# A change to a kernel

A Trainium2 kernel in raw Bass. Each change is traced through the code before it is run; then its result is given, and at the end why.

## The inputs

From the reference program:

~~~python
kernel_name = 'mk_vit_tower_d1_tok_img512_r4_8607b3'
~~~

The reference program's inputs, by name, type and shape:

~~~text
x: float32 [128, 3, 64, 64]
L0_tok_w: float32 [128, 768]
L0_tok_b: float32 [128]
L0_attn_qkv_w: float32 [384, 128]
L0_attn_proj_w: float32 [128, 128]
L0_attn_proj_b: float32 [128]
L0_ffn_router_w: float32 [128, 8]
L0_ffn_router_b: float32 [8]
L0_ffn_Wi: float32 [8, 128, 512]
L0_ffn_Wh: float32 [8, 128, 512]
L0_ffn_b: float32 [8, 512]
L0_ffn_Wo: float32 [8, 128, 128]
L0_ffn_bo: float32 [8, 128]
~~~

## The kernel

This version passes the check below. Parts that the changes do not touch are left out, as marked.

~~~python
from contextlib import ExitStack
import concourse.bass as bass
from concourse import mybir
ALU = mybir.AluOpType
ACT = mybir.ActivationFunctionType
AX_X = mybir.AxisListType.X
F32 = mybir.dt.float32
F16 = mybir.dt.float16
I32 = mybir.dt.int32
P = 128
IMAGES = 128
PATCHES = 16
TOKENS = IMAGES * PATCHES
KCH = 6
HEADS, DH = 8, 16
EXPERTS, TOPK = 8, 2
GATES = 4 * P
ROW_TILES = 4
SUPER = ROW_TILES * P
NSUPER = TOKENS // SUPER
TILES = NSUPER * ROW_TILES
STREAMS = 2
ROUNDS = NSUPER // STREAMS
LN_EPS = 1e-5
RSQRT_GUESS = float(0x5F3759DF)
NEWTON = 3
BIG = 3.0e38
TINY = 2.0 ** -100
W_TOP = 1024.0
EXPONENT = 0x7F800000
TWICE_BIAS = float(254 << 23)
IN_HI, IN_LO, HID_HI, HID_LO = range(4)
SEQ = EXPERTS * TOPK * PATCHES
HALF = SEQ // 2
UNROLL = P // PATCHES
BODIES = IMAGES // UNROLL
C_IDENT = 0
C_BAND = 128
C_OWN = 160
C_RANK = 166
C_COLS = 174
def vit_moe_lstm_kernel(nc, patches, tok_w, tok_b, qkv_w, proj_w, proj_b, router_w, router_b,
                        w_in, w_hid, gate_b, w_out, out_b, consts, out):
    with ExitStack() as ctx:
        def sb(name, shape, dt=F32):
            return ctx.enter_context(nc.sbuf_tensor(name, shape, dt))
        def sem(name):
            return ctx.enter_context(nc.semaphore(name))
        quads = [ctx.enter_context(nc.psum_tensor(f"quad{z}", [P, 4, 512], F32)) for z in range(2)]
# ... lines 50 to 62 left out
        stage = sb("stage", [P, 3, GATES])
        big = sb("big", [P, 2, GATES])
        scl = sb("scl", [P, 10])
# ... lines 66 to 77 left out
        B = []
        for flat in (work[:, :], mix[:, :, :].rearrange("p e n -> p (e n)")):
# ... lines 80 to 84 left out
            for name in ("h1", "xn", "vt"):
                one[name + "_f"] = one[name]
                one[name] = one[name].rearrange("p (t c) -> p t c", c=P)
            one["ax"] = one["kx"]
            one["kx"] = one["kx"].rearrange("p (h n) -> p h n", h=2)
            B.append(one)
        st = sb("st", [P, STREAMS, 8, 32])
        sti = sb("sti", [P, STREAMS, ROW_TILES], I32)
        bn = sb("bn", [P, STREAMS, ROW_TILES, 6])
        lg = sb("lg", [P, 6, TILES, EXPERTS])
        rt = sb("rt", [P, 8, TILES])
        ck = sb("ck", [P, TILES, 4 * EXPERTS])
        maskT = big[:, :, :].rearrange("p a n -> p (a n)").bitcast(F16)
        xm = sb("xm", [P, 2, 2, SEQ], F16)
        h16 = sb("h16", [P, 2, 2, SEQ], F16)
        hs = sb("hs", [P, 2, SEQ])
        gt = work[:, 0:12 * P].rearrange("p (g n) -> p g n", g=2)
        prod = work[:, 12 * P:16 * P].rearrange("p (g n) -> p g n", g=2)
        thc = sb("thc", [P, 2, P])
        hc = sb("hc", [P, SEQ])
        mst = sb("mst", [P, 2, 2 * SEQ], F16)
        yT = work[:, 24 * P:25 * P]
        cst_s = work[:, 4 * SUPER:4 * SUPER + 4 * SEQ].rearrange("p (h n) -> p h n", h=2)
        scr_c = nc.dram_tensor("scr_c", [IMAGES, 16, PATCHES], F32).ap()
        scr_m = nc.dram_tensor("scr_m", [IMAGES, 16, PATCHES], F16).ap()
        names = """const_in w_small_in w_out_in stage_in stage_free diff_ready top_ready prep_done w_ready
            xT_ready zeroed xm_ready ones_ready passed dve_done tok_w_in routed gap_ready gexp_ready ck_ready yT_psum yT_ready y_psum y_ready y_out""".split()
        S = {n: sem(n) for n in names}
        names = """patches_in patches_first embedded hT_ready h1_tr h1_ready xn_ready xn_tr xnT_ready qkv_ready q_copied v_copied
            kx_ready scores_ready split_ready shifted exp_ready axT_ready heads_ready oT_ready proj_ready h2_ready
            xn2_ready xn2_tr xn2T_ready xT_hi xT_lo router_ready ck_tr ckT_ready
            gates_ready ifg_ready o_ready c_ready tr_ready thc_ready h_ready hid_ready low_ready hc_done mixed m_in c_in prod_ready
            scr_stored""".split()
        pair = {n: [sem(f"{n}{z}") for z in range(2)] for n in names}
        block = ctx.enter_context(nc.Block())
        patches_v = patches.rearrange("(c p) n -> p c n", p=P)
        out_v = out.rearrange("(t p) c -> p t c", p=P)
        @block.sync
        def _(sp):
            def load_patches(z, i):
                tokens = bass.ds((i * STREAMS + z) * SUPER, SUPER)
                for chunks, arrived in ((slice(0, KCH // 2), "patches_first"), (slice(KCH // 2, KCH), "patches_in")):
                    sp.dma_start(B[z]["pt"][:, chunks, :], patches_v[:, chunks, tokens]
                                 ).then_inc(pair[arrived][z], 16)
            sp.dma_start(tokw[:, :, :], tok_w.rearrange("(c p) n -> p c n", p=P)).then_inc(S["tok_w_in"], 16)
            load_patches(0, 0)
            sp.dma_start(tokb[:, :], tok_b).then_inc(S["w_small_in"], 16)
            sp.dma_start(cst[:, :], consts).then_inc(S["const_in"], 16)
            load_patches(1, 0)
            sp.dma_start(qkvw[:, :, :], qkv_w.rearrange("p (t n) -> p t n", t=3)).then_inc(S["w_small_in"], 16)
            sp.dma_start(projw[:, :], proj_w).then_inc(S["w_small_in"], 16)
            sp.dma_start(projb[:, :], proj_b.partition_broadcast(P)).then_inc(S["w_small_in"], 16)
            sp.dma_start(rw_sb[:, :], router_w).then_inc(S["w_small_in"], 16)
            sp.dma_start(rb_sb[:, :], router_b.partition_broadcast(P)).then_inc(S["w_small_in"], 16)
            def load_expert(e):
                for dst, src in ((stage[1:P, 0, :], w_in[bass.ds(e, 1), 1:P, :]),
                                 (stage[0:1, 0, :], gate_b[bass.ds(e, 1), :].unsqueeze(1)),
                                 (stage[:, 1, :], w_hid[bass.ds(e, 1), :, :])):
                    sp.dma_start(dst, src.rearrange("e p n -> (e p) n")).then_inc(S["stage_in"], 16)
                sp.dma_start(stage[1:P, 2, :], w_in[bass.ds(e, 1), 0, :].rearrange("e n -> (e n)")
                             .partition_broadcast(P - 1)).then_inc(S["stage_in"], 16)
            load_expert(0)
            sp.dma_start(wo[:, :, :], w_out.rearrange("e p n -> p e n")).then_inc(S["w_out_in"], 16)
            sp.dma_start(bo2[:, :], out_b).then_inc(S["w_out_in"], 16)
            for z in range(STREAMS):
                sp.wait_ge(pair["embedded"][z], 1)
                load_patches(z, 1)
            with sp.Fori(0, EXPERTS - 1) as e:
                sp.wait_ge(S["stage_free"], e + 1)
                sp.sem_inc(S["passed"])
                load_expert(e + 1)
            def load_masks(n, half):
                src = scr_m[bass.ds(2 * n, 2), :, :].rearrange("s k b -> (s k b)")
                sp.dma_start(mst[1:P, half, :], src.partition_broadcast(P - 1)).then_inc(pair["m_in"][half], 16)
            def load_weights(n, half):
                src = scr_c[bass.ds(2 * n, 2), :, :].rearrange("s k b -> (s k b)")
                sp.dma_start(cst_s[:, half, :], src.partition_broadcast(P)).then_inc(pair["c_in"][half], 16)
            def store_tile(t, n):
                sp.wait_ge(S["y_ready"], n)
                sp.sem_inc(S["passed"])
                sp.dma_start(out_v[:, bass.ds(t, 1), :], h2[:, bass.ds(t, 1), :]).then_inc(S["y_out"], 16)
            def store_routing(n):
                z, window = n % STREAMS, slice(n * SUPER, (n + 1) * SUPER)
                sp.wait_ge(pair["ckT_ready"][z], n // STREAMS + 1)
                for scr, src in ((scr_m, maskT[16:32, window]), (scr_c, ckT[0:16, window])):
                    sp.dma_start(scr[bass.ds(n * 32, 32), :, :].rearrange("s k b -> k s b"),
                                 src.rearrange("k (s b) -> k s b", b=PATCHES)).then_inc(pair["scr_stored"][z], 16)
            store_routing(0)
            store_routing(1)
# ... lines 174 to 180 left out
            for z in range(STREAMS):
                sp.wait_ge(pair["scr_stored"][z], 32 * ROUNDS)
            def steps(j, first, last):
                for u in range(0, UNROLL, 4):
                    if last and u == UNROLL - 4:
# ... lines 186 to 206 left out
        def _(pe):
            def tiles(z, bank):
                return [quads[z][:, bank, t * P:(t + 1) * P] for t in range(ROW_TILES)]
            def turn_rows(z, bank, rows, ready):
                for t in range(ROW_TILES):
                    m = pe.transpose(tiles(z, bank)[t], rows[t], ident)
                m.then_inc(pair[ready][z], 1)
            def embed(z, i):
                for c in range(KCH):
                    if c % (KCH // 2) == 0:
                        pe.wait_ge(pair["patches_in" if c else "patches_first"][z], (i + 1) * 16)
                    m = pe.matmul(quads[z][:, 0, :], tokw[:, c, :], B[z]["pt"][:, c, :],
                                  start=c == 0, stop=c == KCH - 1)
                m.then_inc(pair["embedded"][z], 1)
            pe.wait_ge(S["tok_w_in"], 16)
            for z in range(STREAMS):
                embed(z, 0)
            pe.wait_ge(S["w_small_in"], 16 * 6)
            pe.wait_ge(S["const_in"], 16)
            def attention(i, last):
                for z in range(STREAMS):
                    pe.wait_ge(pair["hT_ready"][z], i + 1)
# ... lines 229 to 232 left out
                for z in range(STREAMS):
# ... lines 234 to 237 left out
                    for t in range(ROW_TILES):
                        m = pe.matmul(tiles(z, 3)[t], xnT[:, t * P:(t + 1) * P], qkvw[:, 2, :], start=True, stop=True)
                    m.then_inc(pair["qkv_ready"][z], 1)
                for z in range(STREAMS):
                    qT, kx = B[z]["qT"], B[z]["kx"]
                    pe.wait_ge(pair["q_copied"][z], i + 1)
                    pe.wait_ge(pair["v_copied"][z], i + 1)
                    pe.wait_ge(pair["kx_ready"][z], i + 1)
                    pe.sem_inc(S["passed"])
                    for t in range(ROW_TILES):
                        for c in range(4):
                            for j in range(4):
                                tok = slice(t * P + 32 * j, t * P + 32 * j + 32)
                                m = pe.matmul(quads[z][32 * j:32 * j + 32, c, t * 64:(t + 1) * 64],
                                              qT[32 * c:32 * c + 32, tok], kx[32 * c:32 * c + 32, :, tok],
                                              start=True, stop=True)
                    m.then_inc(pair["scores_ready"][z], 1)
                if not last:
                    for z in range(STREAMS):
                        pe.wait_ge(pair["split_ready"][z], i + 1)
                        embed(z, i + 1)
                for z in range(STREAMS):
                    vt, axT = B[z]["vt"], B[z]["axT"].rearrange("p (r q) -> p r q", q=32)
                    if not last:
                        pe.wait_ge(pair["hT_ready"][z], i + 2)
                    pe.wait_ge(pair["axT_ready"][z], i + 1)
                    pe.sem_inc(S["passed"])
                    for t in range(ROW_TILES):
                        for j in range(4):
                            for c in range(4):
                                b0 = c * 8 + t * 2
                                m = pe.matmul(quads[z][32 * c:32 * c + 32, j, t * 64:(t + 1) * 64],
                                              vt[32 * j:32 * j + 32, t, 32 * c:32 * c + 32],
                                              axT[32 * j:32 * j + 32, b0:b0 + 2, :], start=True, stop=True)
                    m.then_inc(pair["heads_ready"][z], 1)
                for z in range(STREAMS):
                    pe.wait_ge(pair["oT_ready"][z], i + 1)
                    for t in range(ROW_TILES):
                        m = pe.matmul(tiles(z, 0)[t], B[z]["oT"][:, t * P:(t + 1) * P], projw[:, :],
                                      start=True, stop=True)
                    m.then_inc(pair["proj_ready"][z], 1)
                for z in range(STREAMS):
                    pe.wait_ge(pair["xn2_ready"][z], i + 1)
# ... lines 281 to 296 left out
            def gates(g, par):
                return gate_bank[g][par]
            def from_inputs(g, s, par, passes=range(3)):
                pe.wait_ge(S["xm_ready"], s + 1)
                for n in passes:
                    part, w = ((0, IN_HI), (0, IN_LO), (1, IN_HI))[n]
                    for q in range(4):
                        e = 4 * g + q
                        pe.matmul(gates(g, par)[32 * q:32 * q + 32], xm[:, par, part, 32 * e:32 * e + 32],
                                  w16[:, e, w, :], start=n == 0, stop=False)
# ... lines 307 to 319 left out
            def turn(g, s):
                pe.wait_ge(pair["o_ready"][g], s + 1)
                pe.transpose(turned[g][:, 0:P], gt[:, g, 3 * P:4 * P], ident)
                pe.wait_ge(pair["c_ready"][g], s + 1)
                pe.transpose(turned[g][:, P:2 * P], gt[:, g, 4 * P:5 * P], ident).then_inc(pair["tr_ready"][g], 1)
            pe.wait_ge(S["w_ready"], 1)
            pe.wait_ge(S["zeroed"], 1)
            for z in range(STREAMS):
# ... lines 328 to 331 left out
            def output(t, operands):
                tokens = bass.ds(t * P, P)
                for n in operands:
                    if n == 0:
                        pe.wait_ge(S["yT_ready"], t + 1)
                        for g in range(2):
                            pe.wait_ge(pair["mixed"][g], t * UNROLL + (UNROLL + 1))
                        pe.matmul(yT_bank, bo2[:, :], ckT[0:2 * EXPERTS, tokens], start=True, stop=False)
                    else:
                        m = pe.matmul(yT_bank, wo[:, n - 1, :], mix[:, n - 1, tokens], start=False, stop=n == EXPERTS)
                if EXPERTS in operands:
                    m.then_inc(S["yT_psum"], 1)
            def turn_output(t):
                pe.wait_ge(S["yT_ready"], t + 2)
                pe.wait_ge(S["y_ready"], t + 1)
                pe.transpose(y_bank, yT, ident).then_inc(S["y_psum"], 1)
            OUTPUT_AT = [(0, 1), (2,), (3,), (4,), (5,), (6,), (7, 8), ()]
            def steps(j, first, last):
                for u in range(UNROLL):
                    s, par = j * UNROLL + u, u % 2
# ... lines 352 to 375 left out
        def _(act):
            def copy(z, i, after, dst, bank, ready):
                act.wait_ge(pair[after][z], i + 1)
                act.activation(dst, quads[z][:, bank, :], ACT.Copy).then_inc(pair[ready][z], 1)
            def own_head(z, dst, src, n, scale=C_OWN):
                return act.activation(dst, src, ACT.Identity, scale=cst[:, scale + n:scale + n + 1])
            act.wait_ge(S["w_small_in"], 16 * 6)
            act.wait_ge(S["const_in"], 16)
            def embedding(z, i):
                act.wait_ge(pair["embedded"][z], i + 1)
                act.activation(B[z]["hT"], quads[z][:, 0, :], ACT.Identity, bias=tokb[:, 0:1]
                               ).then_inc(pair["hT_ready"][z], 1)
            for z in range(STREAMS):
                embedding(z, 0)
            def attention(i, last):
                for z in range(STREAMS):
                    copy(z, i, "h1_tr", B[z]["h1_f"], 1, "h1_ready")
                for z in range(STREAMS):
                    copy(z, i, "xn_tr", B[z]["xnT"], 2, "xnT_ready")
                for z in range(STREAMS):
                    act.wait_ge(pair["qkv_ready"][z], i + 1)
                    own_head(z, B[z]["kx"][:, 0, :], quads[z][:, 1, :], 0)
                    own_head(z, B[z]["kx"][:, 1, :], quads[z][:, 1, :], 1).then_inc(pair["kx_ready"][z], 1)
                    copy(z, i, "qkv_ready", B[z]["qT"], 0, "q_copied")
                    copy(z, i, "qkv_ready", B[z]["vt_f"], 3, "v_copied")
                for z in range(STREAMS):
                    act.wait_ge(pair["scores_ready"][z], i + 1)
                    s_all = quads[z][:, :, 0:256].rearrange("p c (r i k) -> p c r i k", i=2, k=PATCHES)
                    for n, dst in enumerate(("s_b", "s_e")):
                        ins = own_head(z, B[z][dst].rearrange("p (c r k) -> p c r k", c=4, k=PATCHES),
                                       s_all[:, :, :, n, :], n + 2)
                    ins.then_inc(pair["split_ready"][z], 1)
                for w in range(2):
                    for z in range(STREAMS):
                        act.wait_ge(pair["shifted"][z], i * 2 + (w + 1))
                        act.activation(B[z]["s_e"], B[z]["s_b"], ACT.Exp).then_inc(pair["exp_ready"][z], 1)
                    if not last:
                        embedding(w, i + 1)
                for z in range(STREAMS):
                    act.wait_ge(pair["h2_ready"][z], i + 1)
                    act.activation(h2[:, bass.ds((i * STREAMS + z) * ROW_TILES, ROW_TILES), :], B[z]["h1"], ACT.Copy)
                    copy(z, i, "xn2_tr", B[z]["xnT"], 1, "xn2T_ready")
                    act.wait_ge(pair["xn2T_ready"][z], i + 1)
                    act.activation(xT[:, 0, bass.ds((i * STREAMS + z) * SUPER, SUPER)], B[z]["xnT"], ACT.Copy
                                   ).then_inc(pair["xT_hi"][z], 1)
            with act.Fori(0, ROUNDS - 1) as i:
                attention(i, False)
            attention(ROUNDS - 1, True)
            act.wait_ge(S["gap_ready"], 1)
            act.activation(rt[:, 7, :], rt[:, 6, :], ACT.Exp).then_inc(S["gexp_ready"], 1)
            for n in range(NSUPER):
                z, bank, window = n % STREAMS, 2 + n // STREAMS, slice(n * SUPER, (n + 1) * SUPER)
                act.wait_ge(pair["ck_tr"][z], n // STREAMS + 1)
                act.activation(maskT[0:32, window], quads[z][0:32, bank, :], ACT.Copy)
                act.activation(ckT[:, window], quads[z][0:32, bank, :], ACT.Copy).then_inc(pair["ckT_ready"][z], 1)
            def gate_tanh(g, s, par, gates, ready):
                if ready == "ifg_ready":
                    act.wait_ge(pair["gates_ready"][g], s + 1)
                act.activation(gt[:, g, gates], gate_bank[g][par][:, gates], ACT.Tanh, scale=unscale[:, g:g + 1]
                               ).then_inc(pair[ready][g], 1)
            def cell_tanh(g, s):
                act.wait_ge(pair["tr_ready"][g], s + 1)
                act.activation(thc[:, g, :], turned[g][:, P:2 * P], ACT.Tanh, scale=0.5
                               ).then_inc(pair["thc_ready"][g], 1)
            IFG, O = slice(0, 3 * P), slice(3 * P, 4 * P)
            act.wait_ge(S["w_ready"], 1)
            gate_tanh(0, 0, 0, IFG, "ifg_ready")
            def copy_output(t):
                act.wait_ge(S["yT_psum"], t + 1)
                act.activation(yT, yT_bank, ACT.Copy).then_inc(S["yT_ready"], 1)
            def steps(j, first, last):
                for u in range(UNROLL):
                    s, par = j * UNROLL + u, u % 2
                    gate_tanh(0, s, par, O, "o_ready")
                    if u == UNROLL - 1 and not first:
                        copy_output(j - 1)
                    gate_tanh(1, s, par, IFG, "ifg_ready")
                    cell_tanh(0, s)
                    gate_tanh(1, s, par, O, "o_ready")
                    cell_tanh(1, s)
                    if not (last and u == UNROLL - 1):
                        gate_tanh(0, s + 1, 1 - par, IFG, "ifg_ready")
            steps(0, True, False)
            with act.Fori(1, BODIES - 1) as j:
                steps(j, False, False)
            steps(BODIES - 1, False, True)
            copy_output(BODIES - 1)
        @block.vector
        def _(dve):
            LINKS = 130
            dve.wait_ge(S["const_in"], 16)
            dve.wait_ge(S["w_small_in"], 16 * 6)
            def attention(i, last):
                count, last = [0], [None, None]
                def both(op, after=None, times=(1, 1), ready=None):
                    for z in range(STREAMS):
                        if last[z] is not None:
                            done, per_round, n = last[z]
                            dve.wait_ge(done, i * per_round + n)
                        if after is not None:
                            dve.wait_ge(pair[after][z], i * times[0] + times[1])
                        ins = op(z)
                        if ready is not None:
                            last[z] = (pair[ready][z], times[0], times[1])
                            ins.then_inc(pair[ready][z], 1)
                        else:
                            count[0] += 1
                            last[z] = (S["dve_done"], LINKS, count[0])
                            ins.then_inc(S["dve_done"], 1)
                def joint(op, waits=True):
                    if waits:
                        done, per_round, n = last[1]
                        dve.wait_ge(done, i * per_round + n)
                    count[0] += 1
                    last[0] = last[1] = (S["dve_done"], LINKS, count[0])
                    op().then_inc(S["dve_done"], 1)
                def tt(out, a, b, op):
                    return dve.tensor_tensor(out, a, b, op)
                def ts(out, a, s1, s2, op0, op1=None):
                    if op1 is None:
                        return dve.tensor_scalar(out, a, s1, None, op0)
                    return dve.tensor_scalar(out, a, s1, s2, op0, op1)
                def stt(out, a, s1, b, op0, op1):
                    return dve.scalar_tensor_tensor(out=out, in0=a, scalar=s1, in1=b, op0=op0, op1=op1)
                def small(z, n, width=ROW_TILES):
                    return st[:, z, n, 0:width]
                def layernorm(src, after, ready):
                    for t in range(ROW_TILES):
                        both(lambda z: dve.bn_stats(bn[:, z, t, :], B[z][src][:, t, :]), after if t == 0 else None)
                    even, odd, m2 = bn[:, :, :, 1], bn[:, :, :, 4], (bn[:, :, :, 2], bn[:, :, :, 5])
                    total, delta, var, y, t = (st[:, :, n, 0:ROW_TILES] for n in (0, 1, 3, 4, 5))
                    joint(lambda: tt(delta, even, odd, ALU.subtract))
                    joint(lambda: tt(var, *m2, ALU.add), False)
                    joint(lambda: tt(total, even, odd, ALU.add), False)
                    joint(lambda: stt(delta, delta, 0.25 * P, delta, ALU.mult, ALU.mult))
                    joint(lambda: ts(total, total, 0.5, None, ALU.mult), False)
                    joint(lambda: tt(var, delta, var, ALU.add))
                    joint(lambda: ts(var, var, 1.0 / P, LN_EPS, ALU.mult, ALU.add))
                    joint(lambda: ts(sti[:, :, :], var.bitcast(I32), 1, None, ALU.logical_shift_right))
                    joint(lambda: ts(y.bitcast(I32), sti[:, :, :], -1.0, RSQRT_GUESS, ALU.mult, ALU.add))
                    for _ in range(NEWTON):
                        joint(lambda: stt(t, y, -0.5, y, ALU.mult, ALU.mult))
                        joint(lambda: tt(t, t, var, ALU.mult))
                        joint(lambda: stt(y, t, 1.5, y, ALU.add, ALU.mult))
                    for t in range(ROW_TILES):
                        both(lambda z: ts(B[z]["xn"][:, t, :], B[z][src][:, t, :], st[:, z, 0, t:t + 1],
                                          st[:, z, 4, t:t + 1], ALU.subtract, ALU.mult),
                             ready=ready if t == ROW_TILES - 1 else None)
                def keys(a):
                    return a.rearrange("p (r k) -> p r k", k=PATCHES)
                def per_row(z, n):
                    return small(z, n, 32).unsqueeze(2).to_broadcast([P, 32, PATCHES])
                def own_col(n):
                    return cst[:, C_OWN + n:C_OWN + n + 1]
                def weights_top(n):
                    dve.wait_ge(S["diff_ready"], i * 4 + (n + 1))
                    power, minus_inverse = scl[:, 0:1], scl[:, 1:2]
                    chain = (lambda: stt(big[:, :, :], stage[:, 0:2, :], -1.0, stage[:, 0:2, :], ALU.mult, ALU.max),
                             lambda: dve.tensor_reduce(scl[:, 8:9], big[:, :, :].rearrange("p a n -> p (a n)"), AX_X, ALU.max),
                             lambda: ts(scl[:, 8:9], scl[:, 8:9], TINY, None, ALU.max),
                             lambda: ts(power.bitcast(I32), scl[:, 8:9].bitcast(I32), EXPONENT, None,
                                        ALU.bitwise_and),
                             lambda: ts(scl[:, 8:9].bitcast(I32), power.bitcast(I32), -1.0, TWICE_BIAS, ALU.mult,
                                        ALU.add),
                             lambda: ts(minus_inverse, scl[:, 8:9], -1.0, None, ALU.mult))
                    for m, op in enumerate(chain):
                        if m < len(chain) - 1:
                            count[0] += 1
                            op().then_inc(S["dve_done"], 1)
                            dve.wait_ge(S["dve_done"], i * LINKS + count[0])
                        else:
                            op().then_inc(S["top_ready"], 1)
                layernorm("h1", "h1_ready", "xn_ready")
                weights_top(0)
                both(lambda z: tt(B[z]["h1"], B[z]["h1"], projb[:, :].unsqueeze(1).to_broadcast([P, ROW_TILES, P]),
                                  ALU.add))
                weights_top(1)
                both(lambda z: tt(B[z]["s_a"], B[z]["s_b"], B[z]["s_e"], ALU.add), "split_ready")
                for w in range(2):
                    band = cst[:, C_BAND + w * PATCHES:C_BAND + (w + 1) * PATCHES] \
                        .unsqueeze(1).to_broadcast([P, 32, PATCHES])
                    both(lambda z: tt(keys(B[z]["s_b"]), keys(B[z]["s_a"]), band, ALU.add))
                    both(lambda z: dve.tensor_reduce(small(z, 0, 32), keys(B[z]["s_b"]), AX_X, ALU.max))
                    both(lambda z: tt(keys(B[z]["s_b"]), keys(B[z]["s_b"]), per_row(z, 0), ALU.subtract),
                         None, (2, w + 1), "shifted")
                    both(lambda z: dve.tensor_reduce(small(z, 1, 32), keys(B[z]["s_e"]), AX_X, ALU.add),
                         "exp_ready", (2, w + 1))
                    both(lambda z: dve.reciprocal(small(z, 2, 32), small(z, 1, 32)))
                    dst = "s_p" if w == 0 else "s_e"
                    both(lambda z: tt(keys(B[z][dst]), keys(B[z]["s_e"]), per_row(z, 2), ALU.mult))
                both(lambda z: tt(B[z]["s_p"], B[z]["s_p"], B[z]["s_e"], ALU.add))
                for h in range(2):
                    both(lambda z: ts(B[z]["ax"].rearrange("p (r k) -> p r k", k=32)
                                      [:, :, h * PATCHES:(h + 1) * PATCHES], keys(B[z]["s_p"]), own_col(2 + h),
                                      None, ALU.mult))
                both(lambda z: dve.transpose(B[z]["axT"], B[z]["ax"]), ready="axT_ready")
                weights_top(2)
                for j in range(4):
                    def parts(z):
                        return (quads[z][:, j, 0:256].rearrange("p (t h q) -> p t h q", t=4, h=2),
                                B[z]["oT"].rearrange("p (t j q) -> p t j q", t=4, j=4)[:, :, j, :])
                    both(lambda z: ts(parts(z)[1], parts(z)[0][:, :, 0, :], own_col(4), None, ALU.mult),
                         "heads_ready" if j == 0 else None)
                    both(lambda z: stt(parts(z)[1], parts(z)[0][:, :, 1, :], own_col(5), parts(z)[1],
                                       ALU.mult, ALU.add), ready="oT_ready" if j == 3 else None)
                both(lambda z: tt(B[z]["h1_f"], B[z]["h1_f"], quads[z][:, 0, :], ALU.add), "proj_ready",
                     ready="h2_ready")
                layernorm("h1", "h2_ready", "xn2_ready")
                weights_top(3)
                for_all = lambda z: bass.ds((i * STREAMS + z) * SUPER, SUPER)
                both(lambda z: tt(xT[:, 1, for_all(z)], B[z]["xnT"], xT[:, 0, for_all(z)], ALU.subtract), "xT_hi",
                     ready="xT_lo")
                both(lambda z: tt(lg[:, LOGITS, bass.ds((i * STREAMS + z) * ROW_TILES, ROW_TILES)],
                                  quads[z][:, 2, 0:32].rearrange("p (t e) -> p t e", e=EXPERTS),
                                  rb_sb[:, :].unsqueeze(1).to_broadcast([P, ROW_TILES, EXPERTS]), ALU.add),
                     "router_ready")
                assert count[0] == LINKS, count[0]
            LOGITS, SCORE, FIRST, SECOND, REST, EQUAL = range(6)
            with dve.Fori(0, ROUNDS - 1) as i:
                attention(i, False)
            attention(ROUNDS - 1, True)
            chained = [0]
            def chain(ins):
                chained[0] += 1
                ins.then_inc(S["routed"], 1)
                dve.wait_ge(S["routed"], chained[0])
            def cols(n):
                return rt[:, n, :].unsqueeze(2).to_broadcast([P, TILES, EXPERTS])
            rank = cst[:, C_RANK:C_RANK + EXPERTS].unsqueeze(1).to_broadcast([P, TILES, EXPERTS])
            dve.wait_ge(S["dve_done"], ROUNDS * LINKS)
            for n, (src, hot) in enumerate(((LOGITS, FIRST), (REST, SECOND))):
                chain(dve.tensor_reduce(rt[:, n, :], lg[:, src], AX_X, ALU.max))
                chain(dve.tensor_tensor(lg[:, EQUAL], lg[:, src], cols(n), ALU.is_equal))
                chain(dve.tensor_tensor(lg[:, SCORE], lg[:, EQUAL], rank, ALU.mult))
                chain(dve.tensor_reduce(rt[:, 2, :], lg[:, SCORE], AX_X, ALU.max))
                chain(dve.tensor_tensor(lg[:, hot], lg[:, SCORE], cols(2), ALU.is_equal))
                if n == 0:
                    chain(dve.scalar_tensor_tensor(out=lg[:, REST], in0=lg[:, FIRST], scalar=-BIG,
                                                   in1=lg[:, LOGITS], op0=ALU.mult, op1=ALU.add))
            dve.tensor_tensor(rt[:, 6, :], rt[:, 1, :], rt[:, 0, :], ALU.subtract).then_inc(S["gap_ready"], 1)
            def choice(k, rows):
                return ck[:, :, rows:rows + 16].rearrange("p t (e k) -> p t e k", k=2)[:, :, :, k]
# ... lines 618 to 644 left out
            def products(g, s):
                dve.wait_ge(pair["ifg_ready"][g], s + 1)
                dve.scalar_tensor_tensor(out=prod[:, g, :].rearrange("p (a u) -> p a u", u=P),
                                         in0=gt[:, g, 0:2 * P].rearrange("p (a u) -> p a u", u=P), scalar=1.0,
                                         in1=gt[:, g, 2 * P:].rearrange("p (a u) -> p a u", a=2)[:, :, 0:P],
                                         op0=ALU.add, op1=ALU.mult).then_inc(pair["prod_ready"][g], 1)
            def cell(g, s):
                dve.wait_ge(pair["prod_ready"][g], s + 1)
                dve.scalar_tensor_tensor(out=gt[:, g, 4 * P:5 * P], in0=prod[:, g, P:], scalar=0.5,
                                         in1=prod[:, g, 0:P], op0=ALU.mult, op1=ALU.add
                                         ).then_inc(pair["c_ready"][g], 1)
            def cols(g):
                return slice(g * HALF, (g + 1) * HALF)
            def hidden_high(g, s, par):
                dve.wait_ge(pair["thc_ready"][g], s + 1)
                dve.scalar_tensor_tensor(out=h16[:, par, 0, cols(g)], in0=turned[g][:, 0:P], scalar=1.0,
                                         in1=thc[:, g, :], op0=ALU.add, op1=ALU.mult
                                         ).then_inc(pair["h_ready"][g], 1)
            def hidden_low(g, s, par):
                dve.wait_ge(pair["hc_done"][g], s + 1)
                dve.scalar_tensor_tensor(out=hs[:, par, cols(g)], in0=turned[g][:, 0:P], scalar=1.0,
                                         in1=thc[:, g, :], op0=ALU.add, op1=ALU.mult
                                         ).then_inc(pair["hid_ready"][g], 1)
                dve.wait_ge(pair["h_ready"][g], s + 2)
                dve.wait_ge(pair["hid_ready"][g], s + 1)
                dve.tensor_tensor(h16[:, par, 1, cols(g)], hs[:, par, cols(g)], h16[:, par, 0, cols(g)],
                                  ALU.subtract).then_inc(pair["low_ready"][g], 1)
            def masked_input(s, par, half, in_half, count):
                dve.wait_ge(pair["m_in"][half], count)
                x_s = xT[:, :, bass.ds(s * PATCHES, PATCHES)].unsqueeze(2).to_broadcast([P, 2, 16, PATCHES])
                m_s = mst[:, half, in_half * SEQ:(in_half + 1) * SEQ].unsqueeze(1).to_broadcast([P, 2, SEQ])
                dve.tensor_tensor(xm[:, par, :, :].rearrange("p a (k b) -> p a k b", b=PATCHES), x_s,
                                   m_s.rearrange("p a (k b) -> p a k b", b=PATCHES), ALU.mult
                                   ).then_inc(S["xm_ready"], 1)
# ... lines 679 to 684 left out
            def add_output(t):
                dve.wait_ge(S["y_psum"], t + 1)
                row = h2[:, bass.ds(t, 1), :]
                dve.tensor_tensor(row, y_bank.unsqueeze(1), row, ALU.add).then_inc(S["y_ready"], 1)
            def steps(j, first, last):
                for u in range(UNROLL):
                    s, par = j * UNROLL + u, u % 2
# ... lines 692 to 711 left out
        def _(pool):
# ... lines 713 to 715 left out
            pool.memset(mst[0:1, :, :], 1.0).then_inc(S["ones_ready"], 1)
            pool.memset(scl[:, 7:8], 1.0 / W_TOP).then_inc(S["ones_ready"], 1)
            pool.memset(scl[:, 6:7], -W_TOP).then_inc(S["ones_ready"], 1)
            pool.memset(stage[0:1, 2, :], 0.0).then_inc(S["ones_ready"], 1)
            pool.memset(scl[:, 9:10], 0.0).then_inc(S["ones_ready"], 1)
            pool.wait_ge(S["ones_ready"], 5)
            STEPS = 9
            with pool.Fori(0, EXPERTS) as e:
                count = [0]
                def step(ins):
                    count[0] += 1
                    ins.then_inc(S["prep_done"], 1)
                    pool.wait_ge(S["prep_done"], e * STEPS + count[0])
                    pool.sem_inc(S["passed"])
                pool.wait_ge(S["stage_in"], (e + 1) * 64)
                pool.sem_inc(S["passed"])
                both, top = stage[:, 0:2, :], [scl[:, n:n + 1] for n in range(8)]
                zero2 = scl[:, 9:10].unsqueeze(2).to_broadcast([P, 2, GATES])
                step(pool.tensor_tensor(stage[:, 0, :], stage[:, 0, :], stage[:, 2, :], ALU.subtract))
                pool.sem_inc(S["diff_ready"])
                pool.wait_ge(S["top_ready"], e + 1)
                pool.sem_inc(S["passed"])
                step(pool.partition_all_reduce(scl[:, 2:4], scl[:, 0:2], P, bass.bass_isa.ReduceOp.max))
# ... lines 739 to 747 left out
                pool.sem_inc(S["stage_free"])
                assert count[0] == STEPS
            for e in range(EXPERTS):
                q = slice(32 * (e % 4), 32 * (e % 4) + 32)
                pool.tensor_copy(unscale[q, e // 4:e // 4 + 1], unscale8[q, e:e + 1]).then_inc(S["ones_ready"], 1)
            pool.wait_ge(S["w_out_in"], 32)
            pool.tensor_scalar(bo2[:, :], bo2[:, :], 2.0, None, ALU.mult).then_inc(S["ones_ready"], 1)
            pool.wait_ge(S["ones_ready"], 5 + EXPERTS + 1)
            pool.memset(scl[:, 0:1], 0.0).then_inc(S["w_ready"], 1)
            def weighted_state(g, s, par, half, in_half, count):
                cols = slice(g * HALF, (g + 1) * HALF)
                if g == 0:
                    pool.wait_ge(pair["c_in"][half], count)
                pool.wait_ge(pair["hid_ready"][g], s + 1)
                pool.wait_ge(pair["mixed"][g], s + 1)
# ... lines 763 to 767 left out
                pool.tensor_tensor(mix[:, 4 * g:4 * g + 4, bass.ds(s * PATCHES, PATCHES)], by_choice[:, :, 0, :],
                                   by_choice[:, :, 1, :], ALU.add).then_inc(pair["mixed"][g], 1)
            def steps(j, last):
                for u in range(UNROLL):
                    s, par = j * UNROLL + u, u % 2
                    for g in range(2):
                        weighted_state(g, s, par, u // 2 % 2, par, j * (16 * UNROLL // 4) + (u // 4 + 1) * 16)
# ... lines 775 to 777 left out
def kernel(x, L0_tok_w, L0_tok_b, L0_attn_qkv_w, L0_attn_proj_w, L0_attn_proj_b, L0_ffn_router_w,
# ... lines 779 to 815 left out
    for name, arr in laid:
        arr = _np.ascontiguousarray(arr)
        arrays[f"in_{name}_dram"] = arr
        args.append(nc.dram_tensor(f"in_{name}_dram", arr.shape, _mybir.dt.from_np(arr.dtype),
                                   kind="ExternalInput").ap())
    args.append(nc.dram_tensor("out_dram", (TOKENS, P), _mybir.dt.float32, kind="ExternalOutput").ap())
# ... lines 822 to 825 left out
~~~

## The check

Each version is built for the chip and then run in the instruction-level simulator with its race detector on. The run must end, and the outputs must be finite and agree with the reference within bounds. A version can fail by a data race, a semaphore race, a deadlock, NaN or inf, wrong values, a read of memory that it has not written, or a refusal by the build. The simulator fills memory that was never written with NaN and refuses most reads of bytes that still belong to an earlier tile.

## Change 1, to the kernel above

~~~diff
--- before.py
+++ after.py
@@ -107,11 +107,11 @@
         cst_s = work[:, 4 * SUPER:4 * SUPER + 4 * SEQ].rearrange("p (h n) -> p h n", h=2)
         scr_c = nc.dram_tensor("scr_c", [IMAGES, 16, PATCHES], F32).ap()
         scr_m = nc.dram_tensor("scr_m", [IMAGES, 16, PATCHES], F16).ap()
-        names = """const_in w_small_in w_out_in stage_in stage_free diff_ready top_ready prep_done w_ready
+        names = """const_in w_small_in w_out_in stage_in stage_free diff_ready top_ready top_done prep_done w_ready
             xT_ready zeroed xm_ready ones_ready passed dve_done tok_w_in routed gap_ready gexp_ready ck_ready yT_psum yT_ready y_psum y_ready y_out""".split()
         S = {n: sem(n) for n in names}
         names = """patches_in patches_first embedded hT_ready h1_tr h1_ready xn_ready xn_tr xnT_ready qkv_ready q_copied v_copied
-            kx_ready scores_ready split_ready shifted exp_ready axT_ready heads_ready oT_ready proj_ready h2_ready
+            kx_ready scores_ready split_ready shifted exp_ready p_ready ax_ready axT_ready heads_ready oT_ready proj_ready h2_ready
             xn2_ready xn2_tr xn2T_ready xT_hi xT_lo router_ready ck_tr ckT_ready
             gates_ready ifg_ready o_ready c_ready tr_ready thc_ready h_ready hid_ready low_ready hc_done mixed m_in c_in prod_ready
             scr_stored""".split()
@@ -396,8 +396,6 @@
                     act.wait_ge(pair["qkv_ready"][z], i + 1)
                     own_head(z, B[z]["kx"][:, 0, :], quads[z][:, 1, :], 0)
                     own_head(z, B[z]["kx"][:, 1, :], quads[z][:, 1, :], 1).then_inc(pair["kx_ready"][z], 1)
-                    copy(z, i, "qkv_ready", B[z]["qT"], 0, "q_copied")
-                    copy(z, i, "qkv_ready", B[z]["vt_f"], 3, "v_copied")
                 for z in range(STREAMS):
                     act.wait_ge(pair["scores_ready"][z], i + 1)
                     s_all = quads[z][:, :, 0:256].rearrange("p c (r i k) -> p c r i k", i=2, k=PATCHES)
@@ -411,6 +409,13 @@
                         act.activation(B[z]["s_e"], B[z]["s_b"], ACT.Exp).then_inc(pair["exp_ready"][z], 1)
                     if not last:
                         embedding(w, i + 1)
+                for z in range(STREAMS):
+                    act.wait_ge(pair["p_ready"][z], i + 1)
+                    for n in range(2):
+                        ins = own_head(z, B[z]["ax"].rearrange("p (r k) -> p r k", k=32)
+                                       [:, :, n * PATCHES:(n + 1) * PATCHES],
+                                       B[z]["s_p"].rearrange("p (r k) -> p r k", k=PATCHES), n + 2)
+                    ins.then_inc(pair["ax_ready"][z], 1)
                 for z in range(STREAMS):
                     act.wait_ge(pair["h2_ready"][z], i + 1)
                     act.activation(h2[:, bass.ds((i * STREAMS + z) * ROW_TILES, ROW_TILES), :], B[z]["h1"], ACT.Copy)
@@ -462,32 +467,50 @@
             copy_output(BODIES - 1)
         @block.vector
         def _(dve):
-            LINKS = 130
+            LINKS = 104
             dve.wait_ge(S["const_in"], 16)
             dve.wait_ge(S["w_small_in"], 16 * 6)
+            def weights_top(e):
+                dve.wait_ge(S["diff_ready"], e + 1)
+                power, minus_inverse, top = (scl[:, n:n + 1] for n in (0, 1, 8))
+                chain = (lambda: dve.tensor_reduce(top, stage[:, 0:2, :].rearrange("p a n -> p (a n)"), AX_X, ALU.max,
+                                                   apply_absolute_value=True),
+                         lambda: dve.tensor_scalar(top, top, TINY, None, ALU.max),
+                         lambda: dve.tensor_scalar(power.bitcast(I32), top.bitcast(I32), EXPONENT, None,
+                                                   ALU.bitwise_and),
+                         lambda: dve.tensor_scalar(top.bitcast(I32), power.bitcast(I32), -1.0, TWICE_BIAS,
+                                                   ALU.mult, ALU.add),
+                         lambda: dve.tensor_scalar(minus_inverse, top, -1.0, None, ALU.mult))
+                for m, op in enumerate(chain):
+                    if m < len(chain) - 1:
+                        op().then_inc(S["top_done"], 1)
+                        dve.wait_ge(S["top_done"], e * (len(chain) - 1) + (m + 1))
+                    else:
+                        op().then_inc(S["top_ready"], 1)
+            TOPS = 4
             def attention(i, last):
-                count, last = [0], [None, None]
+                count, before = [0], [None, None]
                 def both(op, after=None, times=(1, 1), ready=None):
                     for z in range(STREAMS):
-                        if last[z] is not None:
-                            done, per_round, n = last[z]
+                        if before[z] is not None:
+                            done, per_round, n = before[z]
                             dve.wait_ge(done, i * per_round + n)
                         if after is not None:
                             dve.wait_ge(pair[after][z], i * times[0] + times[1])
                         ins = op(z)
                         if ready is not None:
-                            last[z] = (pair[ready][z], times[0], times[1])
+                            before[z] = (pair[ready][z], times[0], times[1])
                             ins.then_inc(pair[ready][z], 1)
                         else:
                             count[0] += 1
-                            last[z] = (S["dve_done"], LINKS, count[0])
+                            before[z] = (S["dve_done"], LINKS, count[0])
                             ins.then_inc(S["dve_done"], 1)
                 def joint(op, waits=True):
                     if waits:
-                        done, per_round, n = last[1]
+                        done, per_round, n = before[1]
                         dve.wait_ge(done, i * per_round + n)
                     count[0] += 1
-                    last[0] = last[1] = (S["dve_done"], LINKS, count[0])
+                    before[0] = before[1] = (S["dve_done"], LINKS, count[0])
                     op().then_inc(S["dve_done"], 1)
                 def tt(out, a, b, op):
                     return dve.tensor_tensor(out, a, b, op)
@@ -527,29 +550,12 @@
                     return small(z, n, 32).unsqueeze(2).to_broadcast([P, 32, PATCHES])
                 def own_col(n):
                     return cst[:, C_OWN + n:C_OWN + n + 1]
-                def weights_top(n):
-                    dve.wait_ge(S["diff_ready"], i * 4 + (n + 1))
-                    power, minus_inverse = scl[:, 0:1], scl[:, 1:2]
-                    chain = (lambda: stt(big[:, :, :], stage[:, 0:2, :], -1.0, stage[:, 0:2, :], ALU.mult, ALU.max),
-                             lambda: dve.tensor_reduce(scl[:, 8:9], big[:, :, :].rearrange("p a n -> p (a n)"), AX_X, ALU.max),
-                             lambda: ts(scl[:, 8:9], scl[:, 8:9], TINY, None, ALU.max),
-                             lambda: ts(power.bitcast(I32), scl[:, 8:9].bitcast(I32), EXPONENT, None,
-                                        ALU.bitwise_and),
-                             lambda: ts(scl[:, 8:9].bitcast(I32), power.bitcast(I32), -1.0, TWICE_BIAS, ALU.mult,
-                                        ALU.add),
-                             lambda: ts(minus_inverse, scl[:, 8:9], -1.0, None, ALU.mult))
-                    for m, op in enumerate(chain):
-                        if m < len(chain) - 1:
-                            count[0] += 1
-                            op().then_inc(S["dve_done"], 1)
-                            dve.wait_ge(S["dve_done"], i * LINKS + count[0])
-                        else:
-                            op().then_inc(S["top_ready"], 1)
                 layernorm("h1", "h1_ready", "xn_ready")
-                weights_top(0)
                 both(lambda z: tt(B[z]["h1"], B[z]["h1"], projb[:, :].unsqueeze(1).to_broadcast([P, ROW_TILES, P]),
                                   ALU.add))
-                weights_top(1)
+                weights_top(i * TOPS + 1)
+                both(lambda z: dve.tensor_copy(B[z]["qT"], quads[z][:, 0, :]), "qkv_ready", ready="q_copied")
+                both(lambda z: dve.tensor_copy(B[z]["vt_f"], quads[z][:, 3, :]), ready="v_copied")
                 both(lambda z: tt(B[z]["s_a"], B[z]["s_b"], B[z]["s_e"], ALU.add), "split_ready")
                 for w in range(2):
                     band = cst[:, C_BAND + w * PATCHES:C_BAND + (w + 1) * PATCHES] \
@@ -563,13 +569,11 @@
                     both(lambda z: dve.reciprocal(small(z, 2, 32), small(z, 1, 32)))
                     dst = "s_p" if w == 0 else "s_e"
                     both(lambda z: tt(keys(B[z][dst]), keys(B[z]["s_e"]), per_row(z, 2), ALU.mult))
-                both(lambda z: tt(B[z]["s_p"], B[z]["s_p"], B[z]["s_e"], ALU.add))
-                for h in range(2):
-                    both(lambda z: ts(B[z]["ax"].rearrange("p (r k) -> p r k", k=32)
-                                      [:, :, h * PATCHES:(h + 1) * PATCHES], keys(B[z]["s_p"]), own_col(2 + h),
-                                      None, ALU.mult))
-                both(lambda z: dve.transpose(B[z]["axT"], B[z]["ax"]), ready="axT_ready")
-                weights_top(2)
+                    if w == 0 and not last:
+                        weights_top(i * TOPS + 2)
+                both(lambda z: tt(B[z]["s_p"], B[z]["s_p"], B[z]["s_e"], ALU.add), ready="p_ready")
+                both(lambda z: dve.transpose(B[z]["axT"], B[z]["ax"]), "ax_ready", ready="axT_ready")
+                weights_top(i * TOPS + (2 if last else 3))
                 for j in range(4):
                     def parts(z):
                         return (quads[z][:, j, 0:256].rearrange("p (t h q) -> p t h q", t=4, h=2),
@@ -581,7 +585,7 @@
                 both(lambda z: tt(B[z]["h1_f"], B[z]["h1_f"], quads[z][:, 0, :], ALU.add), "proj_ready",
                      ready="h2_ready")
                 layernorm("h1", "h2_ready", "xn2_ready")
-                weights_top(3)
+                weights_top(i * TOPS + (3 if last else 4))
                 for_all = lambda z: bass.ds((i * STREAMS + z) * SUPER, SUPER)
                 both(lambda z: tt(xT[:, 1, for_all(z)], B[z]["xnT"], xT[:, 0, for_all(z)], ALU.subtract), "xT_hi",
                      ready="xT_lo")
@@ -589,8 +593,9 @@
                                   quads[z][:, 2, 0:32].rearrange("p (t e) -> p t e", e=EXPERTS),
                                   rb_sb[:, :].unsqueeze(1).to_broadcast([P, ROW_TILES, EXPERTS]), ALU.add),
                      "router_ready")
-                assert count[0] == LINKS, count[0]
+                assert last or count[0] == LINKS, count[0]
             LOGITS, SCORE, FIRST, SECOND, REST, EQUAL = range(6)
+            weights_top(0)
             with dve.Fori(0, ROUNDS - 1) as i:
                 attention(i, False)
             attention(ROUNDS - 1, True)
~~~

### Trace

1. Hunks in order.
- Names: `top_done` joins `S`; `p_ready` and `ax_ready` join `pair`.
- ACT: the `q_copied` and `v_copied` copies (banks 0 and 3 of `quads[z]`) leave. A block waiting on `p_ready`, writing both halves of `ax` and raising `ax_ready` arrives after the exp loop.
- DVE: `LINKS` goes from 130 to 104. `weights_top(e)` moves out of `attention`, drops the write of `big`, uses `apply_absolute_value=True` and counts on `top_done`. The local `last` becomes `before`.
- DVE body: calls of `weights_top` are renumbered, the q and v copies arrive, the `s_p` sum raises `p_ready`, the two `ax` products leave, and the transpose waits on `ax_ready`. The assert becomes `last or ...`. `weights_top(0)` runs before the loop.

2. Trip numbers. TOKENS is 2048, SUPER 512, NSUPER 4 and ROUNDS 2. So `Fori(0, 1)` runs i=0 once, and then `attention(1, True)` follows. Semaphores: 26 single names plus 47 pairs make 120, below the 256 on the core that the Trainium skill gives in its overview, of which some are reserved.

3. Does 104 match? One layernorm has 8 bn_stats, 18 joint operations and 6 uncounted-by-`ready` normalisations, which makes 32; two make 64. The `projb` sum gives 66 and the `s_a` sum 68. Each w has band, max, sum, reciprocal and product, two each, so 10; both give 88. The heads give 8 + 6 = 14, hence 102, and the router sum gives 104. The q, v, `p_ready`, transpose and `shifted` operations raise their own semaphores. The old figure adds 2 + 4 + 20 and gives 130, which agrees. The last round has the same count, and `ROUNDS * LINKS` = 208 is reached exactly.

4. Does any expert get lost or doubled? Before the loop e=0. Round 0 calls 1, then 2 (w==0, not last), 3 and 4. Round 1 calls 5, skips the w==0 call, then 6 and 7. That is 0 to 7 once each and in order. The flag is the real parameter now, since `before` no longer shadows it.

5. `top_done` values: four increments per call, with waits for `e * 4 + (m + 1)`. For e=0 the waits are 1 to 4, for e=1 they are 5 to 8, for e=4 17 to 20, for e=7 29 to 32. Every increment is followed by its own wait on the same engine, so no other increment can satisfy it.

6. Can `weights_top(0)` at the head hang? It waits `diff_ready >= 1`. Pool needs `ones_ready` 5 and `stage_in` 64; SP issues `load_expert(0)` without any DVE wait. For e=1, SP first waits `embedded[z] >= 1`, which needs `tok_w_in` and patches only, and then `stage_free >= 1`, raised by Pool after `top_ready` 1. The later calls repeat this. No printed Pool wait depends on attention, so the chain advances.

7. Are `scl` columns 0, 1 and 8 safe between experts? DVE's next write follows `diff_ready` e+2. Pool raises that only after its awaited steps of expert e, among them `partition_all_reduce(scl[:, 2:4], scl[:, 0:2], ...)`. That also puts the last read of column 8, by the `minus_inverse` operation, before the next `tensor_reduce` write, through `top_ready`. Within a chain each read follows an awaited write, which matters because the VectorE page of the Trainium skill says a same-engine read after write is not safe without a semaphore.

8. `big` loses its DVE writer. Its printed uses are the old pair of operations and `maskT`, which ACT writes before SP stores it. Seven Pool steps are among the left-out lines, so whether one reads `big` before writing it is not printed. The new reduction reads `stage[:, 0:2, :]` as one 1024-wide row and takes the maximum of magnitudes, the same number as before. Its output `[P, 1]` is float32 in SBUF, a legal shape; the keyword's acceptance by the builder cannot be read from the code.

9. The moved q and v copies. Source bytes come from PE and `qkv_ready[z]` follows the bank 3 matmuls, the last of the group. DVE waits for it at i+1, and the v copy comes after that wait on the same queue. Bank conflict? ACT reads bank 1 for `kx` while DVE reads banks 0 and 3 of the same quad: different banks, which the PSUM page of the Trainium skill measures as clean. PE at that time writes the other quad. Before overwriting all banks with scores, PE waits `q_copied`, `v_copied` and `kx_ready`.

10. With ACT's copies gone, is the first `kx` half still covered? `kx_ready` rides on the second half; ACT is a strict FIFO with the first half ahead of it, and PE still awaits `kx_ready`. The destination has the right size: `qT` and `vt_f` take 512 columns.

11. Write after read on `qT` and `vt`. In round 1 DVE writes `qT` after it passed `split_ready` of round 0, which ACT raised after `scores_ready`. It writes `vt` after it passed `heads_ready` of round 0. Both PE readers are finished. The `before` chain also makes the `s_a` sum wait `v_copied` i+1.

12. The new ACT block. `p_ready[z]` i+1 rides on the last write of `s_p`. `ax` shares bytes with `kx`: the PE score reads of `kx` finished before `scores_ready`, which ACT awaited earlier in the round. The destination view is [P, 32, 16] inside a 32-wide row, the source [P, 32, 16], 512 elements each. `n + 2` selects the same `C_OWN` columns that `own_col(2 + h)` did.

13. Does the transpose read a half-written `ax`? It waits `ax_ready[z]`, attached to the second ACT instruction of a FIFO engine. ACT's reads of `s_p` are then over too, so the round 1 writer of `s_p` cannot meet them. ACT's round 1 write of `kx` comes after its wait on `h2_ready`, which DVE raises after the transpose.

14. A circle among the engines? In round 0 ACT does exp w=0, `embedding(0, 1)`, exp w=1, `embedding(1, 1)`, then `p_ready`. PE embeds after `split_ready`, which is already given. DVE waits in w=0 for expert 2, served by Pool and SP alone. PE then waits `hT_ready` 2 and `axT_ready` 1, and the former needs nothing from the latter. In round 1 no embedding occurs. DVE's wait for `qkv_ready` needs `xnT_ready`, and ACT makes that before any wait on DVE's copies. Nothing closes on itself.

15. Hidden layout: the slices of `work` and `mix` for each name are left out. The q and v writes keep the same lower bound, `qkv_ready`, and the same later consumers. The transpose writes `axT` only after ACT's `s_p` reads, so any overlap of those two within a stream is ordered as well.

16. Weighing: counts, expert numbering and orders all close on printed lines. The riskiest new access is ACT's read of `s_p` and write of `ax` over `kx`, closed by `act.wait_ge(pair["p_ready"][z], i + 1)` and the transpose's `ax_ready` wait. What remains is the builder's view of the new reduction keyword and the unseen Pool steps around `big`. The forecast is that the version passes.

Verdict before the run: it passes the check (chance of passing: 86 in 100).

### Result

The version passed the check.

## Why change 1 passed

A near version failed with a data race:

~~~text
RaceCondition: Single-core race (core 0)
READ(bn) without proper synchronization with prior op WRITE(bn) which is DVE instruction #153, but this READ is only synchronized with DVE instructions through #152.
Prior Instruction I-3360 : DVE BNStats wait:S[dve_done]>=107 out=[dt.float32@bn_set+18:[[48, 128], [1, 6]]] in=[dt.float32@work_set+3968:[[10752, 128], [1, 128]]]  update:S[dve_done]++1
Current Instruction I-3364 : DVE TensorTensor wait:S[dve_done]>=110 out=[dt.float32@st_set+32:[[512, 128], [256, 2], [1, 4]]] in=[dt.float32@bn_set+1:[[48, 128], [6, 8]], dt.float32@bn_set+4:[[48, 128], [6, 8]]] op=AluOpType.subtract  update:S[dve_done]++1
~~~

From that version to this one:

~~~diff
--- before.py
+++ after.py
@@ -468,5 +468,5 @@
         @block.vector
         def _(dve):
-            LINKS = 102
+            LINKS = 104
             dve.wait_ge(S["const_in"], 16)
             dve.wait_ge(S["w_small_in"], 16 * 6)
@@ -490,9 +490,9 @@
             TOPS = 4
             def attention(i, last):
-                count, last = [0], [None, None]
+                count, before = [0], [None, None]
                 def both(op, after=None, times=(1, 1), ready=None):
                     for z in range(STREAMS):
-                        if last[z] is not None:
-                            done, per_round, n = last[z]
+                        if before[z] is not None:
+                            done, per_round, n = before[z]
                             dve.wait_ge(done, i * per_round + n)
                         if after is not None:
@@ -500,16 +500,16 @@
                         ins = op(z)
                         if ready is not None:
-                            last[z] = (pair[ready][z], times[0], times[1])
+                            before[z] = (pair[ready][z], times[0], times[1])
                             ins.then_inc(pair[ready][z], 1)
                         else:
                             count[0] += 1
-                            last[z] = (S["dve_done"], LINKS, count[0])
+                            before[z] = (S["dve_done"], LINKS, count[0])
                             ins.then_inc(S["dve_done"], 1)
                 def joint(op, waits=True):
                     if waits:
-                        done, per_round, n = last[1]
+                        done, per_round, n = before[1]
                         dve.wait_ge(done, i * per_round + n)
                     count[0] += 1
-                    last[0] = last[1] = (S["dve_done"], LINKS, count[0])
+                    before[0] = before[1] = (S["dve_done"], LINKS, count[0])
                     op().then_inc(S["dve_done"], 1)
                 def tt(out, a, b, op):
~~~

The easiest place to break was the bookkeeping of `dve_done`. Every wait is `i * per_round + n`, so `LINKS` must equal the increments one round makes. The code gives 104: 64 from two layernorms, 2 for `projb`, 2 for `s_a`, 20 for the two w passes, 14 for the heads and 2 for the router. `LINKS = 104` therefore keeps the second round's waits exact.

The near version had 102. In round 1 its first joint subtract waited 102 + 8 = 110, while round 0 had already left 104. That value is met after only the sixth of eight `bn_stats`. I-3364 waits exactly 110, and I-3360, which waits 107 = 102 + 5, is the seventh: it writes `bn_set+18`, stream 0, t = 3. The message names this pair.

The kernel's own assertion could not catch the wrong constant. The list `last = [None, None]` hid the flag and is truthy, so `assert last or count[0] == LINKS` always held. The rename to `before` restores the flag, and `if w == 0 and not last` with it. By the code, the near version would also skip expert 4. DVE would then wait for `diff_ready` 6 while Pool waits for `top_ready` 5, with only 4 given (not run).

The count rule comes from the code; the need for a same-engine wait is in the message and on the VectorE page.

On a chip. No chip run of this version is shown, and a pass in the simulator leaves that open.

The trace in hindsight. The forecast was right. Step 3 decided it: its 104, 130 and 208 recount correctly. Step 4 covers the flag and finds experts 0 to 7 once each, and also notes that `before` no longer shadows it, though it does not link that to the assertion.

Step 6 is false in "No printed Pool wait depends on attention". Pool's `pool.wait_ge(S["top_ready"], e + 1)` for e = 1 to 7 is met by `weights_top` calls inside `attention`. Step 14 likewise says expert 2 is "served by Pool and SP alone", but `diff_ready` 3 also needs DVE's own `top_ready` 2 from its earlier call. No circle follows from either.

Step 8 left open the reduction keyword and the unseen Pool steps around `big`; the pass settles both for the build and simulator. Step 15 rested on the left-out buffer layout.

To carry over. When operations leave or join a chain whose waits are computed as round times a constant, recount the increments per round, and check that no local name shadows the flag that guards both the assertion on that constant and the conditional calls.
